# A change to a kernel

A Trainium2 kernel in Tile. Each change is traced through the code before it is run; then its result is given, and at the end why.

## The inputs

From the reference program:

~~~python
kernel_name = 'mk_seq_preln_d1_jaxref_r2_91e817'
def setup_inputs(seed: int=0):
    np.random.seed(seed)
    _w = jnp.asarray
    def _L0_attn_setup():
        import jax, jax.numpy as jnp
        import numpy as np
        import math
        PHI = (1 + math.sqrt(5)) / 2
        TABLE_SIZE = 2048
        TWO_PI = 2.0 * math.pi
        _ang = np.arange(TABLE_SIZE, dtype=np.float32) * (TWO_PI / TABLE_SIZE)
        SIN_T = jnp.asarray(np.sin(_ang))
        COS_T = jnp.asarray(np.cos(_ang))
        def lookup_sin_cos(theta):
            pos = theta / TWO_PI % 1.0 * TABLE_SIZE
            i0f = jnp.floor(pos)
            frac = pos - i0f
            i0 = i0f.astype(jnp.int32) % TABLE_SIZE
            i1 = (i0 + 1) % TABLE_SIZE
            s = SIN_T[i0] * (1.0 - frac) + SIN_T[i1] * frac
            c = COS_T[i0] * (1.0 - frac) + COS_T[i1] * frac
            return (s, c)
        key = jax.random.key(seed)
        ks = jax.random.split(key, 8)
        B, S, D, H = (2, 1024, 512, 16)
        dh = D // H
        return {'x': jax.random.normal(ks[0], (B, S, D), dtype=jnp.float32), 'w_q': jax.random.normal(ks[1], (H, dh), dtype=jnp.float32) * 0.02, 'b_q': jnp.zeros((H, dh), jnp.float32), 'phi_q': jnp.full((H, dh), PHI, jnp.float32), 'w_k': jax.random.normal(ks[2], (H, dh), dtype=jnp.float32) * 0.02, 'b_k': jnp.zeros((H, dh), jnp.float32), 'phi_k': jnp.full((H, dh), PHI, jnp.float32), 'w_v': jax.random.normal(ks[3], (H, dh), dtype=jnp.float32) * 0.02, 'b_v': jnp.zeros((H, dh), jnp.float32), 'w_out': jax.random.normal(ks[4], (D,), dtype=jnp.float32) * 0.02, 'b_out': jnp.zeros((D,), jnp.float32)}
    _L0_attn_in = _L0_attn_setup()
    def _L0_ffn_setup():
        import jax, jax.numpy as jnp
        import numpy as np
        E = 8
        K = 2
        CAPACITY_FACTOR = 1.25
        key = jax.random.key(seed)
        ks = jax.random.split(key, 4)
        B, T, C, H = (8, 1024, 512, 2048)
        x = jax.random.normal(ks[0], (B, T, C), jnp.float32)
        Wr = jax.random.normal(ks[1], (C, E), jnp.float32) * 0.02
        br = jnp.zeros((E,), jnp.float32)
        W1 = jax.random.normal(ks[2], (E, C, H), jnp.float32) * 0.02
        b1 = jnp.zeros((E, H), jnp.float32)
        W2 = jax.random.normal(ks[3], (E, H, C), jnp.float32) * 0.02
        b2 = jnp.zeros((E, C), jnp.float32)
        return {'x': x, 'Wr': Wr, 'br': br, 'W1': W1, 'b1': b1, 'W2': W2, 'b2': b2}
    _L0_ffn_in = _L0_ffn_setup()
    _d = {'L0_attn_x': _L0_attn_in['x'], 'L0_attn_w_q': _L0_attn_in['w_q'], 'L0_attn_b_q': _L0_attn_in['b_q'], 'L0_attn_phi_q': _L0_attn_in['phi_q'], 'L0_attn_w_k': _L0_attn_in['w_k'], 'L0_attn_b_k': _L0_attn_in['b_k'], 'L0_attn_phi_k': _L0_attn_in['phi_k'], 'L0_attn_w_v': _L0_attn_in['w_v'], 'L0_attn_b_v': _L0_attn_in['b_v'], 'L0_attn_w_out': _L0_attn_in['w_out'], 'L0_attn_b_out': _L0_attn_in['b_out'], 'L0_ffn_Wr': _L0_ffn_in['Wr'], 'L0_ffn_br': _L0_ffn_in['br'], 'L0_ffn_W1': _L0_ffn_in['W1'], 'L0_ffn_b1': _L0_ffn_in['b1'], 'L0_ffn_W2': _L0_ffn_in['W2'], 'L0_ffn_b2': _L0_ffn_in['b2']}
    _x0 = _d['L0_attn_x']
    _d['L0_attn_x'] = jax.random.normal(jax.random.fold_in(jax.random.key(seed), 1), (8, 1024, 512), dtype=_x0.dtype)
    del _x0
    return _d
~~~

## The kernel

This version passes the check below.

~~~python
import math
from contextlib import ExitStack
import numpy as np
import concourse.bass as bass
import concourse.tile as tile
from concourse import mybir
from concourse.masks import make_identity
from concourse._compat import with_exitstack
F32 = mybir.dt.float32
I32 = mybir.dt.int32
BF16 = mybir.dt.bfloat16
AF = mybir.ActivationFunctionType
ALU = mybir.AluOpType
AX = mybir.AxisListType
PSUM = bass.MemoryType.PSUM
DRAM = bass.MemoryType.DRAM
P = 128
B, S, D = 8, 1024, 512
H, DH = 16, 32
NT = B * S
NTT = S // P
NCH = D // P
HPC = P // DH
E, HID, TOPK = 8, 2048, 2
CAP = int(S / E * 1.25)
SLOTS = B * CAP
JR = SLOTS // P
NSLOT = E * SLOTS
NHC = HID // P
EPS = 1e-5
TABLE = 2048
STEP = 2.0 * math.pi / TABLE
PER_RAD = TABLE / (2.0 * math.pi)
STEP_ACT = float(np.nextafter(np.float32(STEP), np.float32(0)))
COS_HALF = math.cos(STEP / 2)
LIFT = 2.0 / (2.0 * math.tan(STEP / 2)) ** 2
UNIT = COS_HALF / LIFT
SUM_SHIFT = TABLE / 8
SUM_UNIT = math.sqrt(2.0) * UNIT
ROUNDT = 1.5 * 2.0**23 * TABLE
SPLIT = 1.5 * 2.0**15
SPLIT_MASK = 0x470000FF
SPLIT_BASE = 2.0**15
FUTURE = -1.0e15
@with_exitstack
def preln_attn_moe_kernel(
    ctx: ExitStack,
    tc: tile.TileContext,
    x,
    w_q,
    b_q,
    phi_q,
    w_k,
    b_k,
    phi_k,
    w_v,
    b_v,
    w_out,
    b_out,
    Wr,
    br,
    W1,
    b1,
    W2,
    b2,
    out,
):
    nc = tc.nc
    const = ctx.enter_context(tc.tile_pool(name="const", bufs=1))
    dram = ctx.enter_context(tc.tile_pool(name="dram", bufs=1, space=DRAM))
    xn2_d = dram.tile([NT + P, D], F32, name="xn2_d")
    slot_d = dram.tile([NSLOT + S * TOPK, 2], I32, name="slot_d")
    base_d = dram.tile([NCH, P, 2, S], F32, name="base_d")
    ident = const.tile([P, P], F32, name="ident")
    make_identity(nc, ident)
    quarter_c = const.tile([P, 1], F32, name="quarter_c")
    nc.vector.memset(quarter_c, math.pi / 2)
    split_c = const.tile([P, 1], F32, name="split_c")
    nc.vector.memset(split_c, -(SPLIT_BASE + 0.5))
    ident_b = const.tile([P, P], BF16, name="ident_b")
    nc.vector.tensor_copy(ident_b, ident)
    neg_half = const.tile([P, NTT], F32, name="neg_half")
    nc.vector.memset(neg_half, -0.5)
    ones = const.tile([P, P], F32, name="ones")
    nc.vector.memset(ones, 1.0)
    before = const.tile([P, P], F32, name="before")
    nc.gpsimd.affine_select(
        out=before,
        in_=ones,
        compare_op=ALU.is_gt,
        fill=0.0,
        base=0,
        pattern=[[1, P]],
        channel_multiplier=-1,
    )
    future = const.tile([P, P], BF16, name="future")
    nc.vector.memset(future, 0.0)
    nc.gpsimd.affine_select(
        out=future,
        in_=future,
        compare_op=ALU.is_ge,
        fill=FUTURE,
        base=0,
        pattern=[[1, P]],
        channel_multiplier=-1,
    )
    time_row = const.tile([P, S], F32, name="time_row")
    nc.gpsimd.iota(
        time_row, pattern=[[1, S]], base=0, channel_multiplier=0,
        allow_small_or_imprecise_dtypes=True,
    )
    e_row = const.tile([P, E], F32, name="e_row")
    nc.gpsimd.iota(
        e_row, pattern=[[1, E]], base=0, channel_multiplier=0,
        allow_small_or_imprecise_dtypes=True,
    )
    e_row_low = const.tile([P, E], F32, name="e_row_low")
    nc.vector.tensor_scalar(e_row_low, e_row, float(E), None, ALU.subtract)
    dropped = const.tile([P, NTT, TOPK], F32, name="dropped")
    nc.gpsimd.iota(
        dropped, pattern=[[P * TOPK, NTT], [1, TOPK]], base=NSLOT, channel_multiplier=TOPK,
        allow_small_or_imprecise_dtypes=True,
    )
    wr_sb = const.tile([P, NCH, E], F32, name="wr_sb")
    nc.sync.dma_start(wr_sb, Wr.rearrange("(c p) e -> p c e", p=P))
    br_b = const.tile([P, E], F32, name="br_b")
    nc.sync.dma_start(br_b, br.partition_broadcast(P))
    b1_t = const.tile([P, E * NHC], F32, name="b1_t")
    vecs = const.tile([P, 6 * NCH], F32, name="vecs")
    inv_qk = const.tile([P, 2 * NCH], F32, name="inv_qk")
    def magnitude(t):
        nc.vector.scalar_tensor_tensor(t, t, -1.0, t, ALU.mult, ALU.max)
        nc.vector.tensor_scalar(t, t, 1.0, None, ALU.add)
        nc.vector.reciprocal(t, t)
    def wrap(t, spare):
        nc.vector.tensor_scalar(spare, t, ROUNDT, ROUNDT, ALU.add, ALU.subtract)
        nc.vector.tensor_tensor(t, t, spare, ALU.subtract)
    inv_v = const.tile([P, D], F32, name="inv_v")
    nc.sync.dma_start(inv_v, w_v.rearrange("h d -> (h d)").partition_broadcast(P))
    bias_v = const.tile([P, D], F32, name="bias_v")
    nc.sync.dma_start(bias_v, b_v.rearrange("h d -> (h d)").partition_broadcast(P))
    bias_o = const.tile([P, D], F32, name="bias_o")
    nc.sync.dma_start(bias_o, b_out.partition_broadcast(P))
    inv_o = const.tile([P, H // 2], F32, name="inv_o")
    nc.vector.memset(inv_o, 0.0)
    for a in range(2):
        nc.sync.dma_start(
            inv_o[a * 64 : a * 64 + DH, :],
            w_out.rearrange("(q a d) -> a d q", a=2, d=DH)[a],
        )
    magnitude(inv_o)
    with tc.tile_pool(name="setup", bufs=1) as setup, tc.tile_pool(
        name="setup_ps", bufs=1, space=PSUM
    ) as setup_ps:
        vec_in = setup.tile([6 * NCH, P], F32, name="vec_in")
        for i, v in enumerate((w_q, w_k, b_q, b_k, phi_q, phi_k)):
            nc.sync.dma_start(
                vec_in[i * NCH : (i + 1) * NCH, :], v.rearrange("(c h) d -> c (h d)", h=HPC)
            )
        b1_in = setup.tile([E * NHC, P], F32, name="b1_in")
        nc.sync.dma_start(b1_in, b1.rearrange("e (c p) -> (e c) p", p=P))
        ps = setup_ps.tile([P, 6 * NCH], F32, name="ps_vec")
        nc.tensor.transpose(ps, vec_in, ident[: 6 * NCH, : 6 * NCH])
        nc.vector.tensor_copy(vecs, ps)
        ps = setup_ps.tile([P, P], F32, name="ps_b1")
        nc.tensor.transpose(ps, b1_in, ident)
        nc.vector.tensor_copy(b1_t, ps)
        wqk = vecs[:, : 2 * NCH]
        nc.vector.tensor_copy(inv_qk, wqk)
        magnitude(inv_qk)
        nc.vector.tensor_scalar(inv_qk, inv_qk, PER_RAD, None, ALU.mult)
        spare = setup.tile([P, D], F32, name="spare")
        magnitude(inv_v)
        nc.vector.tensor_scalar(inv_v, inv_v, PER_RAD, None, ALU.mult)
        for t in (bias_v, bias_o):
            nc.vector.tensor_scalar(t, t, PER_RAD, SUM_SHIFT, ALU.mult, ALU.add)
            wrap(t, spare)
        zero = setup.tile([P, D], F32, name="zero")
        nc.vector.memset(zero, 0.0)
        nc.sync.dma_start(out[NT:, :], zero)
        nc.sync.dma_start(xn2_d[NT:, :], zero)
        empty = setup.tile([P, E, JR, 2], I32, name="empty")
        nc.vector.memset(empty, 0)
        nc.gpsimd.iota(
            empty[:, :, :, 0], pattern=[[0, E], [0, JR]], base=NT, channel_multiplier=1
        )
        nc.sync.dma_start(
            slot_d[:NSLOT, :].rearrange("(e p j) c -> p e (j c)", e=E, p=P),
            empty.rearrange("p e j c -> p e (j c)"),
        )
    with ExitStack() as actx:
        actx.enter_context(
            tc.manual_schedule(engines={mybir.EngineType.Activation, mybir.EngineType.PE})
        )
        pool = lambda name, bufs, **kw: actx.enter_context(tc.tile_pool(name=name, bufs=bufs, **kw))
        xp = pool("xp", 2)
        xnp = pool("xnp", 1)
        qkt = pool("qkt", 1)
        trig = pool("trig", 2)
        qkp = pool("qkp", 3)
        vp = pool("vp", 1)
        ep = pool("ep", 1)
        avp = pool("avp", 2)
        small = pool("small", 2)
        row2 = pool("row2", 2)
        ps_sc = pool("ps_sc", 2, space=PSUM)
        ps_av = pool("ps_av", 2, space=PSUM)
        ps_tr = pool("ps_tr", 2, space=PSUM)
        v_tiles = []
        for i in range(2):
            vt = vp.tile([P, NTT, HPC, 2 * DH], F32, name=f"v_{i}", tag=f"v_{i}")
            nc.vector.memset(vt[:, :, :, DH:], 0.0)
            nc.vector.memset(vt[:, :, :, DH : DH + 1], 1.0 / (SUM_UNIT * PER_RAD))
            v_tiles.append(vt)
        def layernorm_stats(xt):
            mv = small.tile([P, NTT, nc.vector.BN_AGGR_DIM], F32, name="mv")
            for t in range(NTT):
                st = small.tile([P, nc.vector.BN_STATS_DIM], F32, name="st")
                nc.vector.bn_stats(st, xt[:, t, :])
                nc.vector.bn_aggr(mv[:, t, :], st)
            rstd = small.tile([P, NTT], F32, name="rstd")
            nc.vector.tensor_scalar(rstd, mv[:, :, 1], EPS, None, ALU.add)
            nc.gpsimd.tensor_tensor(rstd, rstd, neg_half, ALU.pow)
            return mv, rstd
        x_tiles, xn_tiles = {}, {}
        def load_x(b):
            xt = xp.tile([P, NTT, D], F32, name="x_sb")
            src = x[b].rearrange("(t p) d -> p t d", p=P)
            for h in range(2):
                nc.sync.dma_start(xt[:, 4 * h : 4 * h + 4, :], src[:, 4 * h : 4 * h + 4, :])
            x_tiles[b] = xt
        def layernorm1(b):
            xt = x_tiles[b]
            mv, rstd = layernorm_stats(xt)
            xn = xnp.tile([P, NTT, D], F32, name="xn")
            for t in range(NTT):
                nc.vector.tensor_scalar(
                    xn[:, t, :], xt[:, t, :], mv[:, t, 0:1], rstd[:, t : t + 1],
                    ALU.subtract, ALU.mult,
                )
            xn_tiles[b] = xn
        def split(p, f, r):
            nc.vector.tensor_scalar(r, p, ROUNDT, ROUNDT, ALU.add, ALU.subtract)
            nc.vector.tensor_tensor(r, p, r, ALU.subtract)
            nc.vector.tensor_scalar(f, p, SPLIT, None, ALU.add)
            fi = f.bitcast(I32)
            nc.vector.tensor_scalar(fi, fi, SPLIT_MASK, None, ALU.bitwise_and)
        def square(f):
            nc.scalar.activation(f, f, AF.Square, bias=split_c)
        def sine(r):
            nc.scalar.activation(r, r, AF.Sin, scale=STEP_ACT)
        def times(out, f, s):
            nc.vector.scalar_tensor_tensor(out, f, LIFT, s, ALU.add, ALU.mult)
        def qk_pre(n):
            b, c = divmod(n, NCH)
            xn = xn_tiles[b]
            p = qkt.tile([P, 2, S], F32, name="qk_p")
            f = qkt.tile([P, 2, S], F32, name="qk_f")
            r = qkt.tile([P, 2, S], F32, name="qk_r")
            if b == 0:
                for i in range(2):
                    phi = vecs[:, (4 + i) * NCH + c : (4 + i) * NCH + c + 1]
                    bias = vecs[:, (2 + i) * NCH + c : (2 + i) * NCH + c + 1]
                    nc.vector.tensor_scalar(p[:, i, :], time_row, phi, bias, ALU.mult, ALU.add)
                nc.vector.tensor_scalar(p, p, PER_RAD, None, ALU.mult)
                wrap(p, r)
                nc.sync.dma_start(base_d[c], p)
            else:
                nc.sync.dma_start(p, base_d[c])
            for h in range(2):
                ps = ps_tr.tile([P, 4, P], F32, name="ps_t")
                for t in range(4):
                    nc.tensor.transpose(ps[:, t, :], xn[:, 4 * h + t, c * P : (c + 1) * P], ident)
                for i in range(2):
                    cols = p[:, i, 512 * h : 512 * (h + 1)]
                    nc.vector.scalar_tensor_tensor(
                        cols, ps.rearrange("p t q -> p (t q)"),
                        inv_qk[:, i * NCH + c : i * NCH + c + 1], cols, ALU.mult, ALU.add,
                    )
            split(p, f, r)
            return p, f, r
        def qk_abs(st):
            p, f, r = st
            square(f)
            nc.scalar.activation(p, r, AF.Abs)
        def qk_sin(st):
            p, f, r = st
            nc.scalar.activation(p, p, AF.Sin, bias=quarter_c, scale=-STEP_ACT)
            sine(r)
        def qk_post(st):
            c, f, s = st
            times(c, f, c)
            times(s, f, s)
            pairs = []
            for pr in range(2):
                t = qkp.tile([P, 2, S], F32, name="qk")
                for a in range(2):
                    src = slice((2 * pr + a) * DH, (2 * pr + a + 1) * DH)
                    nc.sync.dma_start(t[a * 64 : a * 64 + DH, :, :], c[src, :, :])
                    nc.sync.dma_start(t[a * 64 + DH : a * 64 + 2 * DH, :, :], s[src, :, :])
                pairs.append(t)
            return pairs
        def by_token(t):
            return t.rearrange("p (t f) -> p t f", f=P)
        def along(row, c):
            return row[:, c * P : (c + 1) * P].unsqueeze(1).to_broadcast([P, NTT, P])
        def v_pre(n):
            b, c = divmod(n, NCH)
            p = trig.tile([P, S], F32, name="v_p", bufs=1)
            f = trig.tile([P, S], F32, name="t_f")
            r = trig.tile([P, S], F32, name="t_r")
            p3 = by_token(p)
            nc.vector.tensor_tensor(
                p3, xn_tiles[b][:, :, c * P : (c + 1) * P], along(inv_v, c), ALU.mult
            )
            nc.vector.tensor_tensor(p3, p3, along(bias_v, c), ALU.add)
            split(p, f, r)
            return f, r
        def v_post(n, st):
            heads = lambda t: t.rearrange("p (t a d) -> p t a d", a=HPC, d=DH)
            times(v_tiles[n % 2][:, :, :, :DH], heads(st[0]), heads(st[1]))
        def o_pre(n, p):
            c = n % NCH
            f = trig.tile([P, S], F32, name="t_f")
            r = trig.tile([P, S], F32, name="t_r")
            p3 = by_token(p)
            nc.vector.tensor_tensor(p3, p3, along(bias_o, c), ALU.add)
            split(p, f, r)
            return f, r
        def o_post(n, st):
            f, s = st
            b, ch = divmod(n, NCH)
            times(s, f, s)
            xs = x_tiles[b][:, :, ch * P : (ch + 1) * P]
            nc.vector.scalar_tensor_tensor(xs, by_token(s), SUM_UNIT, xs, ALU.mult, ALU.add)
        def blocks(h):
            return [
                (max(512 * h, kb * P), min(512, 512 * (h + 1) - kb * P)) for kb in range(4 * h + 4)
            ]
        def scores(pair, h):
            es = []
            for kb, (q0, w) in enumerate(blocks(h)):
                ps = ps_sc.tile([P, 2, 512], F32, name="ps_s")
                own = kb >= 4 * h
                for a in range(2):
                    r = slice(a * 64, (a + 1) * 64)
                    nc.tensor.matmul(
                        ps[:, a, :w], lhsT=pair[r, 1, kb * P : (kb + 1) * P],
                        rhs=pair[r, 0, q0 : q0 + w], start=True, stop=not own,
                    )
                if own:
                    for a in range(2):
                        nc.tensor.matmul(
                            ps[:, a, :P], lhsT=ident_b, rhs=future, start=False, stop=True
                        )
                e = ep.tile([P, 2, w], F32, name=f"e_{w}", bufs=6 if w == 512 else 2)
                nc.scalar.activation(
                    e, ps[:, :, :w], AF.Exp, scale=UNIT * UNIT / math.sqrt(2 * DH)
                )
                es.append(e)
                yield es
        def attend(n, pr, h, es):
            vt = v_tiles[n % 2]
            av = ps_av.tile([P, 512], F32, name="av")
            for kb, (q0, w) in enumerate(blocks(h)):
                if kb:
                    yield
                for a in range(2):
                    nc.tensor.matmul(
                        av[a * 64 : (a + 1) * 64, q0 - 512 * h :], lhsT=vt[:, kb, 2 * pr + a, :],
                        rhs=es[kb][:, a, :], start=(kb == 0), stop=(kb == 4 * h + 3),
                    )
            av_sb = avp.tile([P, 512], F32, name="av_sb")
            q = 2 * (n % NCH) + pr
            nc.vector.tensor_scalar(av_sb, av, inv_o[:, q : q + 1], None, ALU.mult)
            yield av_sb
        def run(*gens):
            last, live = [None] * len(gens), list(range(len(gens)))
            while live:
                for i in list(live):
                    try:
                        got = next(gens[i])
                        last[i] = got if got is not None else last[i]
                    except StopIteration:
                        live.remove(i)
            return last
        def turn(pr, h, av_sb, p):
            ps = ps_tr.tile([P, 4, P], F32, name="ps_t")
            for t in range(4):
                nc.tensor.transpose(ps[:, t, :], av_sb[:, t * P : (t + 1) * P], ident)
            av = ps.rearrange("p t (a f) -> p t a f", a=2)
            rec = small.tile([P, 4, 2, 1], F32, name="rec")
            nc.vector.reciprocal(rec, av[:, :, :, DH : DH + 1])
            dst = p.rearrange("p (t a d) -> p t a d", a=HPC, d=DH)
            nc.vector.tensor_tensor(
                dst[:, 4 * h : 4 * h + 4, 2 * pr : 2 * pr + 2, :], av[:, :, :, :DH],
                rec.to_broadcast([P, 4, 2, DH]), ALU.mult,
            )
        scatters = []
        def scatter_some(k):
            for _ in range(min(k, len(scatters))):
                idx, src = scatters.pop(0)
                nc.gpsimd.indirect_dma_start(
                    out=slot_d, out_offset=bass.IndirectOffsetOnAxis(ap=idx, axis=0),
                    in_=src, in_offset=None,
                )
        def router(b):
            xt = x_tiles[b]
            nc.sync.dma_start(
                out[b * S : (b + 1) * S, :].rearrange("(t p) d -> p t d", p=P), xt
            )
            mv, rstd = layernorm_stats(xt)
            prob = small.tile([P, NTT, E], F32, name="prob")
            TT = nc.vector.tensor_tensor
            STT = nc.vector.scalar_tensor_tensor
            def logits(t, xT):
                lg = ps_tr.tile([P, E], F32, name="ps_t")
                for c in range(NCH):
                    nc.tensor.matmul(
                        lg, lhsT=xT[:, c, :], rhs=wr_sb[:, c, :],
                        start=(c == 0), stop=(c == NCH - 1),
                    )
                TT(prob[:, t, :], lg, br_b, ALU.add)
            before_ = None
            for t in range(NTT):
                xn = row2.tile([P, D], F32, name="xn2")
                nc.vector.tensor_scalar(
                    xn, xt[:, t, :], mv[:, t, 0:1], rstd[:, t : t + 1], ALU.subtract, ALU.mult
                )
                r0 = b * S + t * P
                nc.sync.dma_start(xn2_d[r0 : r0 + P, :], xn)
                ps = ps_tr.tile([P, NCH, P], F32, name="ps_t")
                for c in range(NCH):
                    nc.tensor.transpose(ps[:, c, :], xn[:, c * P : (c + 1) * P], ident)
                xT = row2.tile([P, NCH, P], F32, name="xT")
                nc.scalar.copy(xT, ps)
                if before_ is not None:
                    logits(*before_)
                before_ = (t, xT)
                yield
            logits(*before_)
            yield
            def t3(name):
                return small.tile([P, NTT, E], F32, name=name)
            def t2(name):
                return small.tile([P, NTT], F32, name=name)
            def each(t):
                return t.unsqueeze(2).to_broadcast([P, NTT, E])
            def every(t):
                return t.unsqueeze(1).to_broadcast([P, NTT, E])
            top, tmp = t2("top"), t3("tmp")
            nc.vector.tensor_reduce(top, prob, AX.X, ALU.max)
            TT(prob, prob, each(top), ALU.subtract)
            nc.scalar.activation(prob, prob, AF.Exp)
            nc.vector.tensor_reduce(top, prob, AX.X, ALU.add)
            nc.vector.reciprocal(top, top)
            TT(prob, prob, each(top), ALU.mult)
            gate = small.tile([P, NTT, TOPK], F32, name="gate")
            exp_id = small.tile([P, NTT, TOPK], F32, name="exp_id")
            hot = []
            for k in range(TOPK):
                nc.vector.tensor_reduce(gate[:, :, k], prob, AX.X, ALU.max)
                TT(tmp, prob, each(gate[:, :, k]), ALU.is_equal)
                STT(tmp, tmp, -float(E), every(e_row), ALU.mult, ALU.add)
                nc.vector.tensor_reduce(exp_id[:, :, k], tmp, AX.X, ALU.min)
                oh = t3(f"hot_{k}")
                TT(oh, every(e_row_low), each(exp_id[:, :, k]), ALU.is_equal)
                if k + 1 < TOPK:
                    STT(prob, oh, -2.0, prob, ALU.mult, ALU.add)
                hot.append(oh)
            mask, prior = t3("mask"), t3("prior")
            TT(mask, hot[0], hot[1], ALU.add)
            nc.vector.memset(prior[:, 0, :], 0.0)
            for t in range(1, NTT):
                TT(prior[:, t, :], prior[:, t - 1, :], mask[:, t - 1, :], ALU.add)
            yield
            yield
            place = ps_tr.tile([P, NTT, E], F32, name="ps_t")
            flat = lambda t: t.rearrange("p t e -> p (t e)")
            nc.tensor.matmul(flat(place), lhsT=before, rhs=flat(mask), start=True, stop=False)
            nc.tensor.matmul(flat(place), lhsT=ones, rhs=flat(prior), start=False, stop=True)
            spot = small.tile([P, NTT, TOPK], F32, name="spot")
            for k in range(TOPK):
                TT(tmp, hot[k], place, ALU.mult)
                nc.vector.tensor_reduce(spot[:, :, k], tmp, AX.X, ALU.add)
            keep = small.tile([P, NTT, TOPK], F32, name="keep")
            nc.vector.tensor_scalar(keep, spot, float(CAP), None, ALU.is_lt)
            STT(spot, exp_id, float(SLOTS), spot, ALU.mult, ALU.add)
            STT(spot, spot, float(E * SLOTS + b * CAP), dropped, ALU.add, ALU.subtract)
            TT(spot, spot, keep, ALU.mult)
            TT(spot, spot, dropped, ALU.add)
            slot = small.tile([P, NTT, TOPK], I32, name="slot")
            nc.vector.tensor_copy(slot, spot)
            meta = small.tile([P, NTT, TOPK, 2], I32, name="meta")
            nc.gpsimd.iota(
                meta[:, :, :, 0], pattern=[[P, NTT], [0, TOPK]], base=b * S, channel_multiplier=1
            )
            nc.vector.tensor_copy(meta[:, :, :, 1].bitcast(F32), gate)
            for t in range(NTT):
                for k in range(TOPK):
                    scatters.append((slot[:, t, k : k + 1], meta[:, t, k, :]))
            yield
        NCK = B * NCH
        idle = iter(())
        load_x(0)
        layernorm1(0)
        load_x(1)
        qk_st, v_st = qk_pre(0), v_pre(0)
        qk_abs(qk_st)
        qk_sin(qk_st)
        sine(v_st[1])
        square(v_st[0])
        pairs = qk_post(qk_st)
        v_post(0, v_st)
        qk_st, v_st = qk_pre(1), v_pre(1)
        last = None
        route = idle
        for n in range(NCK + 1):
            live, more, late = n < NCK, n + 1 < NCK, last is not None
            scatter_some(4)
            if live:
                pos_n = trig.tile([P, S], F32, name="o_p")
                (e00,) = run(scores(pairs[0], 0))
            if late:
                e11, av10, pos = last
                turn(1, 0, av10, pos)
            if live:
                av11, e01, _ = run(
                    attend(n - 1, 1, 1, e11) if late else idle, scores(pairs[0], 1), route
                )
            else:
                (av11,) = run(attend(n - 1, 1, 1, e11))
            if more:
                qk_abs(qk_st)
                square(v_st[0])
            if live:
                (av00,) = run(attend(n, 0, 0, e00))
            if late:
                turn(1, 1, av11, pos)
                o_st = o_pre(n - 1, pos)
            scatter_some(4)
            if more:
                qk_sin(qk_st)
                sine(v_st[1])
            if late:
                square(o_st[0])
                sine(o_st[1])
            if more:
                next_pairs = qk_post(qk_st)
                v_post(n + 1, v_st)
            if late:
                o_post(n - 1, o_st)
            if live:
                (av01,) = run(attend(n, 0, 1, e01))
                turn(0, 0, av00, pos_n)
            if late and n % NCH == 1 and (n - 1) // NCH + 1 < B and n > 1:
                load_x((n - 1) // NCH + 1)
            route = idle
            if n > 0 and n % NCH == 0:
                route = router(n // NCH - 1)
            if not live:
                run(route)
                break
            if (n + 2) % NCH == 0 and n + 2 < NCK:
                layernorm1((n + 2) // NCH)
            scatter_some(4)
            (e10,) = run(scores(pairs[1], 0))
            if n + 2 < NCK:
                qk_st = qk_pre(n + 2)
                v_st = v_pre(n + 2)
            turn(0, 1, av01, pos_n)
            e11, av10 = run(scores(pairs[1], 1), attend(n, 1, 0, e10))
            scatter_some(4)
            last = (e11, av10, pos_n)
            pairs = next_pairs if more else None
        scatter_some(len(scatters))
    with ExitStack() as fctx:
        pool = lambda name, bufs, **kw: fctx.enter_context(tc.tile_pool(name=name, bufs=bufs, **kw))
        wp = pool("wp", 6)
        hp = pool("hp", 24)
        xep = pool("xep", 2)
        gp = pool("gp", 4)
        yp = pool("yp", 3)
        bp = pool("bp", 2)
        mp = pool("mp", 1)
        ps_h = pool("ps_h", 3, space=PSUM)
        ps_y = pool("ps_y", 3, space=PSUM)
        ps_x = pool("ps_x", 2, space=PSUM)
        meta = mp.tile([P, E, JR, 2], I32, name="slots")
        nc.sync.dma_start(
            meta.rearrange("p e j c -> p e (j c)"),
            slot_d[:NSLOT, :].rearrange("(e p j) c -> p e (j c)", e=E, p=P),
        )
        NQ = 4
        HQ = HID // NQ
        weights = {}
        def load_weights(e):
            w1s, w2s = [], []
            b2_b = bp.tile([P, D], F32, name="b2_b")
            nc.sync.dma_start(b2_b, b2[e].partition_broadcast(P))
            for q in range(NQ):
                t = wp.tile([P, NCH, HQ], F32, name="w1")
                nc.sync.dma_start(
                    t, W1[e, :, q * HQ : (q + 1) * HQ].rearrange("(c p) h -> p c h", p=P)
                )
                w1s.append(t)
            for q in range(NQ):
                t = wp.tile([P, HQ // P, D], F32, name="w2")
                nc.sync.dma_start(
                    t, W2[e, q * HQ : (q + 1) * HQ, :].rearrange("(c p) d -> p c d", p=P)
                )
                w2s.append(t)
            weights[e] = (w1s, w2s, b2_b)
        chunks = []
        for e in range(E):
            for j0 in range(0, JR, 4):
                chunks.append((e, j0, min(4, JR - j0)))
        def gather(e, j0, nj):
            rows_ = []
            for j in range(j0, j0 + nj):
                xg = gp.tile([P, D], F32, name="xg")
                nc.gpsimd.indirect_dma_start(
                    out=xg, out_offset=None, in_=xn2_d,
                    in_offset=bass.IndirectOffsetOnAxis(ap=meta[:, e, j, 0:1], axis=0),
                )
                rows_.append(xg)
            return rows_
        def turn(rows_):
            xe = xep.tile([P, NCH, 4 * P], F32, name="xe")
            for jl, xg in enumerate(rows_):
                ps = ps_x.tile([P, NCH, P], F32, name="ps_g")
                for c in range(NCH):
                    nc.tensor.transpose(ps[:, c, :], xg[:, c * P : (c + 1) * P], ident)
                nc.vector.tensor_copy(xe[:, :, jl * P : (jl + 1) * P], ps)
            return xe
        load_weights(0)
        rows_ = gather(*chunks[0])
        for i, (e, j0, nj) in enumerate(chunks):
            w1s, w2s, b2_b = weights[e]
            nn = nj * P
            xe = turn(rows_)
            if i + 1 < len(chunks):
                rows_ = gather(*chunks[i + 1])
            if j0 == 0 and e + 1 < E:
                load_weights(e + 1)
            hs = []
            for hc in range(NHC):
                ps = ps_h.tile([P, 4 * P], F32, name="ps_hid")
                for c in range(NCH):
                    nc.tensor.matmul(
                        ps[:, :nn],
                        lhsT=w1s[hc // NQ][:, c, (hc % NQ) * P : (hc % NQ + 1) * P],
                        rhs=xe[:, c, :nn], start=(c == 0), stop=(c == NCH - 1),
                    )
                ht = hp.tile([P, 4 * P], F32, name="hid")
                nc.scalar.activation(
                    ht[:, :nn], ps[:, :nn], AF.Relu, bias=b1_t[:, e * NHC + hc : e * NHC + hc + 1]
                )
                hs.append(ht)
            for jl in range(nj):
                ps = ps_y.tile([P, D], F32, name="ps_out")
                for hc in range(NHC):
                    nc.tensor.matmul(
                        ps, lhsT=hs[hc][:, jl * P : (jl + 1) * P], rhs=w2s[hc // NQ][:, hc % NQ, :],
                        start=(hc == 0), stop=(hc == NHC - 1),
                    )
                yt = yp.tile([P, D], F32, name="y")
                nc.vector.tensor_tensor(yt, ps, b2_b, ALU.add)
                nc.vector.tensor_scalar(
                    yt, yt, meta[:, e, j0 + jl, 1:2].bitcast(F32), None, ALU.mult
                )
                nc.gpsimd.indirect_dma_start(
                    out=out,
                    out_offset=bass.IndirectOffsetOnAxis(ap=meta[:, e, j0 + jl, 0:1], axis=0),
                    in_=yt, in_offset=None, compute_op=ALU.add,
                )
_INS = [
    "L0_attn_x", "L0_attn_w_q", "L0_attn_b_q", "L0_attn_phi_q", "L0_attn_w_k", "L0_attn_b_k",
    "L0_attn_phi_k", "L0_attn_w_v", "L0_attn_b_v", "L0_attn_w_out", "L0_attn_b_out",
    "L0_ffn_Wr", "L0_ffn_br", "L0_ffn_W1", "L0_ffn_b1", "L0_ffn_W2", "L0_ffn_b2",
]
def kernel(**inputs):
    import numpy as _np
    import concourse.bacc as _bacc
    import concourse.tile as _tile
    from concourse import mybir as _mybir
    from concourse.bass_utils import run_bass_kernel_spmd as _run
    nc = _bacc.Bacc("TRN2", target_bir_lowering=False, num_devices=1)
    arrays, args = {}, []
    for name in _INS:
        a = _np.ascontiguousarray(inputs[name])
        arrays[f"in_{name}_dram"] = a
        args.append(
            nc.dram_tensor(
                f"in_{name}_dram", a.shape, _mybir.dt.from_np(a.dtype), kind="ExternalInput"
            ).ap()
        )
    args.append(nc.dram_tensor("out_0_dram", (NT + P, D), F32, kind="ExternalOutput").ap())
    with _tile.TileContext(nc) as tc:
        preln_attn_moe_kernel(tc, *args)
    r = _run(nc, [arrays], core_ids=[0])
    return r.results[0]["out_0_dram"][:NT].reshape(B, S, D)
~~~

## The check

Each version is built for the chip and then run in the instruction-level simulator with its race detector on. The run must end, and the outputs must be finite and agree with the reference within bounds. A version can fail by a data race, a semaphore race, a deadlock, NaN or inf, wrong values, a read of memory that it has not written, or a refusal by the build. The simulator fills memory that was never written with NaN and refuses most reads of bytes that still belong to an earlier tile. Tile gives a tile its slot at its first write; tiles of one tag take their slots in the order in which the code first writes them, while other ready work may be reordered; a deadlock over slots is found when the kernel is built.

## Change 1, to the kernel above

~~~diff
--- before.py
+++ after.py
@@ -31,16 +31,17 @@
 TABLE = 2048
 STEP = 2.0 * math.pi / TABLE
 PER_RAD = TABLE / (2.0 * math.pi)
-STEP_ACT = float(np.nextafter(np.float32(STEP), np.float32(0)))
+FINE = 2.0**16
+FRACTION = 0xFFFF
+TURN_SHIFT = 5
+STEP_ACT = float(np.nextafter(np.float32(math.pi / 2.0**31), np.float32(0)))
 COS_HALF = math.cos(STEP / 2)
 LIFT = 2.0 / (2.0 * math.tan(STEP / 2)) ** 2
 UNIT = COS_HALF / LIFT
 SUM_SHIFT = TABLE / 8
 SUM_UNIT = math.sqrt(2.0) * UNIT
-ROUNDT = 1.5 * 2.0**23 * TABLE
-SPLIT = 1.5 * 2.0**15
-SPLIT_MASK = 0x470000FF
-SPLIT_BASE = 2.0**15
+UNITS = PER_RAD * FINE
+ROUNDT = 1.5 * 2.0**23 * TABLE * FINE
 FUTURE = -1.0e15
 @with_exitstack
 def preln_attn_moe_kernel(
@@ -76,7 +77,7 @@
     quarter_c = const.tile([P, 1], F32, name="quarter_c")
     nc.vector.memset(quarter_c, math.pi / 2)
     split_c = const.tile([P, 1], F32, name="split_c")
-    nc.vector.memset(split_c, -(SPLIT_BASE + 0.5))
+    nc.vector.memset(split_c, -0.5)
     ident_b = const.tile([P, P], BF16, name="ident_b")
     nc.vector.tensor_copy(ident_b, ident)
     neg_half = const.tile([P, NTT], F32, name="neg_half")
@@ -168,12 +169,12 @@
         wqk = vecs[:, : 2 * NCH]
         nc.vector.tensor_copy(inv_qk, wqk)
         magnitude(inv_qk)
-        nc.vector.tensor_scalar(inv_qk, inv_qk, PER_RAD, None, ALU.mult)
+        nc.vector.tensor_scalar(inv_qk, inv_qk, UNITS, None, ALU.mult)
         spare = setup.tile([P, D], F32, name="spare")
         magnitude(inv_v)
-        nc.vector.tensor_scalar(inv_v, inv_v, PER_RAD, None, ALU.mult)
+        nc.vector.tensor_scalar(inv_v, inv_v, UNITS, None, ALU.mult)
         for t in (bias_v, bias_o):
-            nc.vector.tensor_scalar(t, t, PER_RAD, SUM_SHIFT, ALU.mult, ALU.add)
+            nc.vector.tensor_scalar(t, t, UNITS, SUM_SHIFT * FINE, ALU.mult, ALU.add)
             wrap(t, spare)
         zero = setup.tile([P, D], F32, name="zero")
         nc.vector.memset(zero, 0.0)
@@ -193,8 +194,8 @@
             tc.manual_schedule(engines={mybir.EngineType.Activation, mybir.EngineType.PE})
         )
         pool = lambda name, bufs, **kw: actx.enter_context(tc.tile_pool(name=name, bufs=bufs, **kw))
-        xp = pool("xp", 2)
-        xnp = pool("xnp", 1)
+        xnp = pool("xnp", 4)
+        xmp = pool("xmp", 1)
         qkt = pool("qkt", 1)
         trig = pool("trig", 2)
         qkp = pool("qkp", 3)
@@ -210,85 +211,100 @@
         for i in range(2):
             vt = vp.tile([P, NTT, HPC, 2 * DH], F32, name=f"v_{i}", tag=f"v_{i}")
             nc.vector.memset(vt[:, :, :, DH:], 0.0)
-            nc.vector.memset(vt[:, :, :, DH : DH + 1], 1.0 / (SUM_UNIT * PER_RAD))
+            nc.vector.memset(vt[:, :, :, DH : DH + 1], 1.0 / (SUM_UNIT * UNITS))
             v_tiles.append(vt)
-        def layernorm_stats(xt):
-            mv = small.tile([P, NTT, nc.vector.BN_AGGR_DIM], F32, name="mv")
-            for t in range(NTT):
+        def inverse_root(var, name):
+            rstd = small.tile([P, var.shape[1]], F32, name=name)
+            nc.vector.tensor_scalar(rstd, var, EPS, None, ALU.add)
+            nc.gpsimd.tensor_tensor(rstd, rstd, neg_half[:, : var.shape[1]], ALU.pow)
+            return rstd
+        xn_tiles, mid_tiles = {}, {}
+        def token_tiles(dram_rows):
+            return dram_rows.rearrange("(t p) d -> p t d", p=P)
+        def load_x(b):
+            halves = []
+            for h in range(2):
+                xt = xnp.tile([P, 4, D], F32, name="xn")
+                nc.sync.dma_start(xt, token_tiles(x[b])[:, 4 * h : 4 * h + 4, :])
+                halves.append(xt)
+            xn_tiles[b] = halves
+        def load_mid(b):
+            xt = xmp.tile([P, NTT, D], F32, name="x_mid")
+            for h in range(2):
+                nc.sync.dma_start(
+                    xt[:, 4 * h : 4 * h + 4, :], token_tiles(x[b])[:, 4 * h : 4 * h + 4, :]
+                )
+            st = small.tile([P, NTT, NCH, nc.vector.BN_STATS_DIM], F32, name="st_mid")
+            mid_tiles[b] = (xt, st)
+        def layernorm1(b, h):
+            xt = xn_tiles[b][h]
+            mv = small.tile([P, 4, nc.vector.BN_AGGR_DIM], F32, name="mv1")
+            for t in range(4):
                 st = small.tile([P, nc.vector.BN_STATS_DIM], F32, name="st")
                 nc.vector.bn_stats(st, xt[:, t, :])
                 nc.vector.bn_aggr(mv[:, t, :], st)
-            rstd = small.tile([P, NTT], F32, name="rstd")
-            nc.vector.tensor_scalar(rstd, mv[:, :, 1], EPS, None, ALU.add)
-            nc.gpsimd.tensor_tensor(rstd, rstd, neg_half, ALU.pow)
-            return mv, rstd
-        x_tiles, xn_tiles = {}, {}
-        def load_x(b):
-            xt = xp.tile([P, NTT, D], F32, name="x_sb")
-            src = x[b].rearrange("(t p) d -> p t d", p=P)
-            for h in range(2):
-                nc.sync.dma_start(xt[:, 4 * h : 4 * h + 4, :], src[:, 4 * h : 4 * h + 4, :])
-            x_tiles[b] = xt
-        def layernorm1(b):
-            xt = x_tiles[b]
-            mv, rstd = layernorm_stats(xt)
-            xn = xnp.tile([P, NTT, D], F32, name="xn")
-            for t in range(NTT):
+            rstd = inverse_root(mv[:, :, 1], "rstd1")
+            for t in range(4):
                 nc.vector.tensor_scalar(
-                    xn[:, t, :], xt[:, t, :], mv[:, t, 0:1], rstd[:, t : t + 1],
+                    xt[:, t, :], xt[:, t, :], mv[:, t, 0:1], rstd[:, t : t + 1],
                     ALU.subtract, ALU.mult,
                 )
-            xn_tiles[b] = xn
-        def split(p, f, r):
-            nc.vector.tensor_scalar(r, p, ROUNDT, ROUNDT, ALU.add, ALU.subtract)
-            nc.vector.tensor_tensor(r, p, r, ALU.subtract)
-            nc.vector.tensor_scalar(f, p, SPLIT, None, ALU.add)
-            fi = f.bitcast(I32)
-            nc.vector.tensor_scalar(fi, fi, SPLIT_MASK, None, ALU.bitwise_and)
+        def split(p, r):
+            nc.vector.tensor_scalar(r, p, TURN_SHIFT, None, ALU.logical_shift_left)
+            nc.vector.tensor_scalar(p, p, FRACTION, None, ALU.bitwise_and)
         def square(f):
-            nc.scalar.activation(f, f, AF.Square, bias=split_c)
+            nc.scalar.activation(f.bitcast(F32), f, AF.Square, bias=split_c, scale=1.0 / FINE)
         def sine(r):
-            nc.scalar.activation(r, r, AF.Sin, scale=STEP_ACT)
+            nc.scalar.activation(r.bitcast(F32), r, AF.Sin, scale=STEP_ACT)
         def times(out, f, s):
-            nc.vector.scalar_tensor_tensor(out, f, LIFT, s, ALU.add, ALU.mult)
-        def qk_pre(n):
+            nc.vector.scalar_tensor_tensor(out, f.bitcast(F32), LIFT, s, ALU.add, ALU.mult)
+        bases = {}
+        def load_base(n):
             b, c = divmod(n, NCH)
-            xn = xn_tiles[b]
-            p = qkt.tile([P, 2, S], F32, name="qk_p")
-            f = qkt.tile([P, 2, S], F32, name="qk_f")
-            r = qkt.tile([P, 2, S], F32, name="qk_r")
+            p = qkt.tile([P, 2, S], F32, name="qk_base")
             if b == 0:
+                r = qkt.tile([P, 2, S], F32, name="qk_c")
                 for i in range(2):
                     phi = vecs[:, (4 + i) * NCH + c : (4 + i) * NCH + c + 1]
                     bias = vecs[:, (2 + i) * NCH + c : (2 + i) * NCH + c + 1]
                     nc.vector.tensor_scalar(p[:, i, :], time_row, phi, bias, ALU.mult, ALU.add)
-                nc.vector.tensor_scalar(p, p, PER_RAD, None, ALU.mult)
+                nc.vector.tensor_scalar(p, p, UNITS, None, ALU.mult)
                 wrap(p, r)
                 nc.sync.dma_start(base_d[c], p)
             else:
                 nc.sync.dma_start(p, base_d[c])
+            bases[n] = p
+        def qk_pre(n):
+            b, c = divmod(n, NCH)
+            base = bases.pop(n)
+            p = qkt.tile([P, 2, S], I32, name="qk_f")
+            r = qkt.tile([P, 2, S], I32, name="qk_r")
             for h in range(2):
                 ps = ps_tr.tile([P, 4, P], F32, name="ps_t")
                 for t in range(4):
-                    nc.tensor.transpose(ps[:, t, :], xn[:, 4 * h + t, c * P : (c + 1) * P], ident)
+                    nc.tensor.transpose(
+                        ps[:, t, :], xn_tiles[b][h][:, t, c * P : (c + 1) * P], ident
+                    )
                 for i in range(2):
-                    cols = p[:, i, 512 * h : 512 * (h + 1)]
+                    cols = (slice(None), i, slice(512 * h, 512 * (h + 1)))
                     nc.vector.scalar_tensor_tensor(
-                        cols, ps.rearrange("p t q -> p (t q)"),
-                        inv_qk[:, i * NCH + c : i * NCH + c + 1], cols, ALU.mult, ALU.add,
+                        p[cols], ps.rearrange("p t q -> p (t q)"),
+                        inv_qk[:, i * NCH + c : i * NCH + c + 1], base[cols], ALU.mult, ALU.add,
                     )
-            split(p, f, r)
-            return p, f, r
+            split(p, r)
+            return p, r
         def qk_abs(st):
-            p, f, r = st
+            f, r = st
             square(f)
-            nc.scalar.activation(p, r, AF.Abs)
+            c = qkt.tile([P, 2, S], F32, name="qk_c")
+            nc.scalar.activation(c, r, AF.Abs)
+            return c, f, r
         def qk_sin(st):
-            p, f, r = st
-            nc.scalar.activation(p, p, AF.Sin, bias=quarter_c, scale=-STEP_ACT)
+            c, f, r = st
+            nc.scalar.activation(c, c, AF.Sin, bias=quarter_c, scale=-STEP_ACT)
             sine(r)
         def qk_post(st):
-            c, f, s = st
+            c, f, s = st[0], st[1], st[2].bitcast(F32)
             times(c, f, c)
             times(s, f, s)
             pairs = []
@@ -302,37 +318,41 @@
             return pairs
         def by_token(t):
             return t.rearrange("p (t f) -> p t f", f=P)
-        def along(row, c):
-            return row[:, c * P : (c + 1) * P].unsqueeze(1).to_broadcast([P, NTT, P])
+        def along(row, c, n=NTT):
+            return row[:, c * P : (c + 1) * P].unsqueeze(1).to_broadcast([P, n, P])
         def v_pre(n):
             b, c = divmod(n, NCH)
-            p = trig.tile([P, S], F32, name="v_p", bufs=1)
-            f = trig.tile([P, S], F32, name="t_f")
-            r = trig.tile([P, S], F32, name="t_r")
-            p3 = by_token(p)
-            nc.vector.tensor_tensor(
-                p3, xn_tiles[b][:, :, c * P : (c + 1) * P], along(inv_v, c), ALU.mult
-            )
-            nc.vector.tensor_tensor(p3, p3, along(bias_v, c), ALU.add)
-            split(p, f, r)
-            return f, r
+            t = trig.tile([P, S], F32, name="v_p", bufs=1)
+            p = t.bitcast(I32)
+            r = trig.tile([P, S], I32, name="t_r")
+            for h in range(2):
+                nc.vector.tensor_tensor(
+                    by_token(t)[:, 4 * h : 4 * h + 4, :],
+                    xn_tiles[b][h][:, :, c * P : (c + 1) * P], along(inv_v, c, 4), ALU.mult,
+                )
+            nc.vector.tensor_tensor(by_token(p), by_token(t), along(bias_v, c), ALU.add)
+            split(p, r)
+            return p, r
+        def heads(t):
+            return t.rearrange("p (t a d) -> p t a d", a=HPC, d=DH)
         def v_post(n, st):
-            heads = lambda t: t.rearrange("p (t a d) -> p t a d", a=HPC, d=DH)
-            times(v_tiles[n % 2][:, :, :, :DH], heads(st[0]), heads(st[1]))
-        def o_pre(n, p):
+            times(v_tiles[n % 2][:, :, :, :DH], heads(st[0]), heads(st[1].bitcast(F32)))
+        def o_pre(n, pos):
             c = n % NCH
-            f = trig.tile([P, S], F32, name="t_f")
-            r = trig.tile([P, S], F32, name="t_r")
-            p3 = by_token(p)
-            nc.vector.tensor_tensor(p3, p3, along(bias_o, c), ALU.add)
-            split(p, f, r)
-            return f, r
+            p = pos.bitcast(I32)
+            r = trig.tile([P, S], I32, name="t_r")
+            nc.vector.tensor_tensor(by_token(p), by_token(pos), along(bias_o, c), ALU.add)
+            split(p, r)
+            return p, r
         def o_post(n, st):
-            f, s = st
+            f, s = st[0], st[1].bitcast(F32)
             b, ch = divmod(n, NCH)
             times(s, f, s)
-            xs = x_tiles[b][:, :, ch * P : (ch + 1) * P]
+            xt, stats = mid_tiles[b]
+            xs = xt[:, :, ch * P : (ch + 1) * P]
             nc.vector.scalar_tensor_tensor(xs, by_token(s), SUM_UNIT, xs, ALU.mult, ALU.add)
+            for t in range(NTT):
+                nc.vector.bn_stats(stats[:, t, ch, :], xt[:, t, ch * P : (ch + 1) * P])
         def blocks(h):
             return [
                 (max(512 * h, kb * P), min(512, 512 * (h + 1) - kb * P)) for kb in range(4 * h + 4)
@@ -374,7 +394,7 @@
             q = 2 * (n % NCH) + pr
             nc.vector.tensor_scalar(av_sb, av, inv_o[:, q : q + 1], None, ALU.mult)
             yield av_sb
-        def run(*gens):
+        def run(*gens, aside=iter(())):
             last, live = [None] * len(gens), list(range(len(gens)))
             while live:
                 for i in list(live):
@@ -383,6 +403,7 @@
                         last[i] = got if got is not None else last[i]
                     except StopIteration:
                         live.remove(i)
+                next(aside, None)
             return last
         def turn(pr, h, av_sb, p):
             ps = ps_tr.tile([P, 4, P], F32, name="ps_t")
@@ -405,11 +426,12 @@
                     in_=src, in_offset=None,
                 )
         def router(b):
-            xt = x_tiles[b]
-            nc.sync.dma_start(
-                out[b * S : (b + 1) * S, :].rearrange("(t p) d -> p t d", p=P), xt
-            )
-            mv, rstd = layernorm_stats(xt)
+            xt, stats = mid_tiles[b]
+            nc.sync.dma_start(token_tiles(out[b * S : (b + 1) * S, :]), xt)
+            mv = small.tile([P, NTT, nc.vector.BN_AGGR_DIM], F32, name="mv")
+            for t in range(NTT):
+                nc.vector.bn_aggr(mv[:, t, :], stats[:, t, :, :].rearrange("p c s -> p (c s)"))
+            rstd = inverse_root(mv[:, :, 1], "rstd")
             prob = small.tile([P, NTT, E], F32, name="prob")
             TT = nc.vector.tensor_tensor
             STT = nc.vector.scalar_tensor_tensor
@@ -473,8 +495,8 @@
             nc.vector.memset(prior[:, 0, :], 0.0)
             for t in range(1, NTT):
                 TT(prior[:, t, :], prior[:, t - 1, :], mask[:, t - 1, :], ALU.add)
-            yield
-            yield
+            for _ in range(6):
+                yield
             place = ps_tr.tile([P, NTT, E], F32, name="ps_t")
             flat = lambda t: t.rearrange("p t e -> p (t e)")
             nc.tensor.matmul(flat(place), lhsT=before, rhs=flat(mask), start=True, stop=False)
@@ -501,22 +523,26 @@
                     scatters.append((slot[:, t, k : k + 1], meta[:, t, k, :]))
             yield
         NCK = B * NCH
-        idle = iter(())
         load_x(0)
-        layernorm1(0)
-        load_x(1)
+        for h in range(2):
+            layernorm1(0, h)
+        load_base(0)
+        load_mid(0)
         qk_st, v_st = qk_pre(0), v_pre(0)
-        qk_abs(qk_st)
+        qk_st = qk_abs(qk_st)
         qk_sin(qk_st)
         sine(v_st[1])
         square(v_st[0])
         pairs = qk_post(qk_st)
         v_post(0, v_st)
+        load_base(1)
         qk_st, v_st = qk_pre(1), v_pre(1)
+        load_base(2)
         last = None
-        route = idle
+        route = iter(())
         for n in range(NCK + 1):
             live, more, late = n < NCK, n + 1 < NCK, last is not None
+            b, c = divmod(n, NCH)
             scatter_some(4)
             if live:
                 pos_n = trig.tile([P, S], F32, name="o_p")
@@ -525,13 +551,18 @@
                 e11, av10, pos = last
                 turn(1, 0, av10, pos)
             if live:
-                av11, e01, _ = run(
-                    attend(n - 1, 1, 1, e11) if late else idle, scores(pairs[0], 1), route
-                )
+                av11, e01 = run(
+                    attend(n - 1, 1, 1, e11) if late else iter(()), scores(pairs[0], 1),
+                    aside=route,
+                )
+                for _ in route:
+                    pass
+                if c == 1 and b > 0:
+                    load_mid(b)
             else:
                 (av11,) = run(attend(n - 1, 1, 1, e11))
             if more:
-                qk_abs(qk_st)
+                qk_st = qk_abs(qk_st)
                 square(v_st[0])
             if live:
                 (av00,) = run(attend(n, 0, 0, e00))
@@ -553,23 +584,24 @@
             if live:
                 (av01,) = run(attend(n, 0, 1, e01))
                 turn(0, 0, av00, pos_n)
-            if late and n % NCH == 1 and (n - 1) // NCH + 1 < B and n > 1:
-                load_x((n - 1) // NCH + 1)
-            route = idle
-            if n > 0 and n % NCH == 0:
-                route = router(n // NCH - 1)
+            if late and c == 0:
+                route = router(b - 1)
             if not live:
                 run(route)
                 break
-            if (n + 2) % NCH == 0 and n + 2 < NCK:
-                layernorm1((n + 2) // NCH)
             scatter_some(4)
             (e10,) = run(scores(pairs[1], 0))
             if n + 2 < NCK:
                 qk_st = qk_pre(n + 2)
                 v_st = v_pre(n + 2)
+            if n + 3 < NCK:
+                load_base(n + 3)
             turn(0, 1, av01, pos_n)
-            e11, av10 = run(scores(pairs[1], 1), attend(n, 1, 0, e10))
+            e11, av10 = run(scores(pairs[1], 1), attend(n, 1, 0, e10), aside=route)
+            if c in (0, 1) and b + 1 < B:
+                if c == 0:
+                    load_x(b + 1)
+                layernorm1(b + 1, c)
             scatter_some(4)
             last = (e11, av10, pos_n)
             pairs = next_pairs if more else None
~~~

### Trace

1. The hunks, in order.
 - Constants: `FINE`, `FRACTION`, `TURN_SHIFT` and `UNITS` appear. `STEP_ACT` and `ROUNDT` are rescaled, and the `SPLIT` constants go.
 - `split_c` becomes -0.5. `inv_qk`, `inv_v`, `bias_v`, `bias_o` and the sum column of `vt` use `UNITS`.
 - Pools: `xp` (2 x 16 KiB) and `xnp` (1 x 16 KiB) become `xnp` (4 x 8 KiB) and `xmp` (1 x 16 KiB).
 - `layernorm1` works in place on half batches. `load_mid` reloads x for the residual, with `st_mid` for statistics.
 - `split` becomes a shift and a mask on I32. `square`, `sine` and `times` use bitcasts.
 - `load_base` prefetches into `qk_base`. Tag `qk_p` goes, `qk_c` comes and `t_f` goes.
 - `o_post` adds `bn_stats` per chunk, and `router` only aggregates.
 - `run` gets `aside`, the router waits six yields, and the loop's load points move.

2. Scale. A turn is 2048 * 65536 = 2^27 units. A shift by 5 makes it 2^32, so an I32 word wraps into [-2^31, 2^31), which is [-pi, pi) times 2^31/pi. The mask 0xFFFF keeps the fraction of one table step, also for negatives in two's complement. `Square` gets f/65536 - 0.5, the same quantity as before. `split` writes `r` from `p` before masking `p`, so the order is right.

3. Can the conversion to I32 overflow? `UNITS` is about 2.14e7. The base is wrapped to at most 2^26 = 6.7e7, since `ROUNDT` = 1.5 * 2^23 * 2^27 has ulp 2^27. The input term is at most about 5.5 * 2.14e7 = 1.2e8. The sum 1.9e8 is far below 2.1e9. Its fp32 ulp is 16 units, 1/4096 of a step, much like the old precision.

4. Are shift and mask legal and exact? The Trainium skill's page on DVE scalar operands says AND and logical shifts are exact on the 32-bit lane and immediates are raw patterns. Both immediates are Python ints on I32 operands, in the form the former mask had. Left shift by 5 drops the high bits, as intended.

5. Sin range. fp32 pi/2^31 lies above true pi/2^31, and `nextafter` takes it below. Even an r that rounds to 2^31 gives 3.1415925, below pi. The cosine path takes pi/2 minus [0, pi], inside the range. `Abs` reads I32 and writes the separate F32 tile `qk_c`. ScalarE computes in fp32, so -2^31 becomes +2^31 there rather than overflowing.

6. In-place type changes. `square` reads I32 `f` and writes the same bytes as F32; `times` then reads `f.bitcast(F32)`. `sine` does the same for `r`, and `qk_post` and both post functions take `st[..].bitcast(F32)`. In `v_pre` F32 `t` is filled by two halves, then one add reads F32 and writes I32 to the same addresses, element for element. `o_pre` does so on `pos`. No reader keeps the wrong view.

7. Normaliser. The `vt` column is 1/(`SUM_UNIT` * `UNITS`), so av times its reciprocal is the value in `UNITS`. `bias_o` carries `UNITS` and 2^8 * 2^16 = 2^24, an eighth of a turn. These agree.

8. Buffer lives in `qkt`, one slot per tag. `qk_c` is first written in the order base 0, abs 0, base 1, base 2, abs 1, base 3, abs 2, and so on. Base 3 is made at n=0 after `qk_post` of item 1 read `qk_c`; abs 2 comes at n=1. `qk_base` for n+3 is written after `qk_pre(n + 2)` has read the previous one. `bases.pop` finds 0, 1, 2 from the prologue and 3 from n=0. At n=1 `load_base(4)` reads `base_d[0]`, a DRAM tile written in the prologue, with the dependency tracked. At n=28, `load_base(31)` is the last and n=29 pops it. No cycle appears.

9. `trig`. `v_p` has one buffer and now lives until `v_post`. `v_pre(n + 2)` follows `v_post(n + 1)` in the same trip. `o_p` has two: pos(n) is finished by `o_post` in trip n+1, and pos(n+2) is first written in trip n+2. `t_r` alternates between v and o, each consumed before the second next write.

10. x halves. `load_x(b+1)` runs at trip 4b into the two slots of batch b-1, last read by `qk_pre` and `v_pre` at trip 4(b-1)+1. `layernorm1(b+1, 0)` follows at 4b and half 1 at 4b+1; the first reader, `qk_pre(4b+4)`, is at 4b+2. For b=0 two slots are free. For b=7 the guard stops it.

11. `x_mid`, one buffer. Could the router of b-1 lose its tile? `router(b - 1)` is created in trip 4b after `o_post(4b-1)`, and its body first runs under `aside=route` in that trip. In trip 4b+1 the aside steps exhaust it before the line `for _ in route`, then `load_mid(b)` is issued, and `o_post(4b)` comes later in that trip. The slot waits for all router readers and the out DMA. The router's PE and ACT work precedes anything depending on the new tile, so the manual order holds no cycle.

12. Router pace. It has 8 + 1 + 6 + 1 = 16 yields. The aside gives about 9 steps in trip 4b and 9 more in 4b+1. The `ps_t` tiles it makes are each consumed by DVE or ACT without waiting for later PE work; `place` waits for a DVE chain whose ACT `Exp` is already queued ahead. At n=32 `c` is 0 and `b - 1` is 7, so `run(route)` finishes the last batch. `mid_tiles[7]` was loaded at n=29.

13. Statistics. `o_post` for ch 0..3 writes all four 6-value records per t over 128 elements each after the residual add; `bn_aggr` gets 24 contiguous values. All are written before trip 4b's router. Equal counts aggregate to the mean and variance over 512.

14. Space, in bytes per partition.
 - const 13344; x pools 32768 + 16384 = 49152; qkt 4 * 8192 = 32768; trig 4096 + 8192 + 8192 = 20480.
 - qkp 24576; vp 16384; ep 24576 + 6144 + 4096 + 2048 = 36864; avp 4096; row2 8192.
 - small: 3008 * 2 = 6016, of which `st_mid` is 1536.
 - Sum 211872. The limit is about 208 KiB, so about 1,000 remain. It fits narrowly. The old sum was 1664 less. PSUM is unchanged: 4 + 2 + 2 banks.

15. Scatters: sixteen per router, up to 16 drained per trip; `slot` and `meta` have two buffers and the next router is four trips away. The final `scatter_some(len(scatters))` empties the list before the expert phase reads `slot_d`.

16. Weighing. No fault was found. The riskiest new access is the single `x_mid` buffer, closed by the router's end before `load_mid(b)`. Remaining doubts are the about 1,000 spare bytes and the builder's and simulator's handling of I32 into ScalarE and of the overflowing shift. The forecast is a pass.

Verdict before the run: it passes the check (chance of passing: 82 in 100).

### Result

The version passed the check. It also gave the right result on a Trainium2 chip.

## Why change 1 passed

A near version read memory that it had not written, or went out of bounds:

~~~text
RuntimeError: Attempt to read data for sbuf tensor st_mid_262 (id: 51) accessed memory that's partially uninitialized
~~~

From that version to this one:

~~~diff
--- before.py
+++ after.py
@@ -545,6 +545,4 @@
             b, c = divmod(n, NCH)
             scatter_some(4)
-            if n > 0 and c == 0:
-                route = router(b - 1)
             if live:
                 pos_n = trig.tile([P, S], F32, name="o_p")
@@ -556,6 +554,10 @@
                 av11, e01 = run(
                     attend(n - 1, 1, 1, e11) if late else iter(()), scores(pairs[0], 1),
-                    aside=route if n % NCH == 0 else iter(()),
-                )
+                    aside=route,
+                )
+                for _ in route:
+                    pass
+                if c == 1 and b > 0:
+                    load_mid(b)
             else:
                 (av11,) = run(attend(n - 1, 1, 1, e11))
@@ -583,6 +585,8 @@
                 (av01,) = run(attend(n, 0, 1, e01))
                 turn(0, 0, av00, pos_n)
+            if late and c == 0:
+                route = router(b - 1)
             if not live:
-                run(router(B - 1))
+                run(route)
                 break
             scatter_some(4)
@@ -595,8 +599,4 @@
             turn(0, 1, av01, pos_n)
             e11, av10 = run(scores(pairs[1], 1), attend(n, 1, 0, e10), aside=route)
-            for _ in route:
-                pass
-            if c == 0 and b > 0:
-                load_mid(b)
             if c in (0, 1) and b + 1 < B:
                 if c == 0:
~~~

The change makes the router depend on statistics written chunk by chunk. `o_post` writes `stats[:, t, ch, :]`, and `router` reads all four records per t through `stats[:, t, :, :]`. The record for chunk 3 of batch b-1 comes from `o_post(n - 1, o_st)` in trip n = 4b. This version executes `if late and c == 0: route = router(b - 1)` later in that trip. The generator body first runs under `run(scores(pairs[1], 1), attend(n, 1, 0, e10), aside=route)`, or under `run(route)` in the last trip, so every record exists.

The near version created the router at the start of the trip. It advanced it in the `attend(n - 1, 1, 1, e11)` run through `aside=route if n % NCH == 0 else iter(())`, before that trip's `o_post`. At n = 4 chunks 0 to 2 were written and chunk 3 was not, which matches "st_mid_262 ... partially uninitialized". That trip is likely; the message names the tile, not the trip.

The deciding rule is Tile's, not one the kernel's code states: Tile tracks accesses in the order they are written, so a read placed before its write gets no dependency on it. The reload is safe too: the aside steps finish the router in trip 4b+1, then `load_mid(b)` is written, then `o_post(4b)`. The chip run also gave the right result.

The trace in hindsight. The forecast was right. Step 13 decided it, "All are written before trip 4b's router", with step 11 placing the creation after `o_post(4b-1)`. The near run confirms that this order matters. Step 16 names the single `x_mid` buffer as riskiest, while the fault actually met nearby was in `st_mid`, which step 13 had closed. The recounts agree: 16 router yields against 9 + 9 aside steps, 211872 bytes with about 1,000 spare, 1664 bytes of growth, and a position spacing of 16 units. The pass and the chip result settle step 16's doubts about space, I32 input to ScalarE and the shift that drops high bits. Steps 4 and 5 rested partly on that handling.

To carry over. When a change splits a statistic into pieces written by several loop trips and a Python generator reads them, find the first `next` that runs the generator body and check that the last piece's write is already issued.
